# A change to a kernel

A Trainium2 kernel in Tile for eight cores. Each change is traced through the code before it is run; then its result is given, and at the end why.

## The inputs

From the reference program:

~~~python
kernel_name = 'mk_xattn_ffn_d1_seqx_r4_cf60b7'
~~~

The reference program's inputs, by name, type and shape, before any split over the cores:

~~~text
x: bfloat16 [16, 112, 256]
ctx_1024: bfloat16 [16, 375, 256]
L0_xattn_Wq: bfloat16 [256, 256]
L0_xattn_bq: bfloat16 [256]
L0_xattn_Wk: bfloat16 [256, 256]
L0_xattn_bk: bfloat16 [256]
L0_xattn_Wv: bfloat16 [256, 256]
L0_xattn_bv: bfloat16 [256]
L0_ffn_weight: bfloat16 [256, 256]
L0_ffn_gamma: bfloat16 [256]
L0_ffn_beta: bfloat16 [256]
~~~

## The kernel

This version passes the check below.

~~~python
import concourse.bass as bass
import numpy as np
import concourse.tile as tile
from concourse import mybir
from concourse.libnrt import (
    PhysicalAddress,
    get_dma_mask_from_physical,
    logical_to_physical_core_id,
)
F32 = mybir.dt.float32
BF = mybir.dt.bfloat16
HF = mybir.dt.float16
ALU = mybir.AluOpType
ACTF = mybir.ActivationFunctionType
AX = mybir.AxisListType
ET = mybir.EngineType
NB, S, D, T = 2, 112, 256, 375
TP, TC = 125, 3
EPS = 1e-5
ROUND = 1536.0
CORES = ("core_a", "core_b", "hbm")
HALF = ((0, 56), (56, 112))
def input_shard_spec():
    return {
        "x": (CORES, None, None),
        "ctx_1024": (CORES, None, None),
    }
def kernel(tc, ins, outs):
    with (
        tc.tile_pool(name="sb", bufs=1) as sb,
        tc.tile_pool(name="ps", bufs=1, space=bass.MemoryType.PSUM) as ps,
        tc.manual_schedule(engines={ET.PE, ET.Activation, ET.DVE, ET.Pool, ET.SP}),
    ):
        body(tc, ins, outs[0], sb, ps)
def body(tc, ins, out, sb, psum):
    nc = tc.nc
    x, ctx = ins["x"], ins["ctx_1024"]
    V, A, G, P, SP = nc.vector, nc.scalar, nc.gpsimd, nc.tensor, nc.sync
    def st(shape, dt, name):
        return sb.tile(shape, dt, name=name)
    xs = st([S, NB, D], BF, "xs")
    SP.dma_start(out=xs[:], in_=x.rearrange("b s d -> s b d"))
    wq = st([128, 2, D], BF, "wq")
    SP.dma_start(out=wq[:], in_=ins["L0_xattn_Wq"].rearrange("(p c) d -> p c d", c=2))
    wk = st([128, 2, D], BF, "wk")
    SP.dma_start(out=wk[:], in_=ins["L0_xattn_Wk"].rearrange("(p c) d -> p c d", c=2))
    cx = [st([TP, TC, D], BF, f"cx{b}") for b in range(NB)]
    SP.dma_start(out=cx[0][:], in_=ctx[0].rearrange("(p c) d -> p c d", c=TC))
    bq = st([128, 2], BF, "bq")
    SP.dma_start(out=bq[:], in_=ins["L0_xattn_bq"].rearrange("(p c) -> p c", c=2))
    wf = st([128, 2, D], BF, "wf")
    SP.dma_start(out=wf[:], in_=ins["L0_ffn_weight"].rearrange("(c p) d -> p c d", c=2))
    wv = st([128, 2, D], BF, "wv")
    SP.dma_start(out=wv[:], in_=ins["L0_xattn_Wv"].rearrange("(c p) d -> p c d", c=2))
    SP.dma_start(out=cx[1][:], in_=ctx[1].rearrange("(p c) d -> p c d", c=TC))
    rows = []
    for n in ("L0_xattn_bv", "L0_ffn_gamma", "L0_ffn_beta"):
        r = st([S, D], BF, n)
        SP.dma_start(out=r[:], in_=ins[n][:].unsqueeze(0).broadcast_to([S, D]))
        rows.append(r)
    bv, gam, bet = rows
    pid = SP.partition_id()
    A.preload_act_table_set("natural_log_exp_and_others")
    ones = st([128, 128], F32, "ones")
    V.memset(ones[:], 1.0)
    idf = st([128, 128], F32, "idf")
    V.memset(idf[:], 1.0)
    G.affine_select(out=idf[:], in_=idf[:], compare_op=ALU.is_equal, fill=0.0, base=0, pattern=[[-1, 128]], channel_multiplier=1)
    negr = st([128, S], HF, "negr")
    V.memset(negr[:], -ROUND)
    oneb = st([128, 1], BF, "oneb")
    V.memset(oneb[:], 1.0)
    sgn = st([128, 2, 2], BF, "sgn")
    for i, v in enumerate((-1.0, 1.0, 2.0, -2.0)):
        V.memset(sgn[:, i // 2, i % 2:i % 2 + 1], v)
    oneh = st([128, 1], HF, "oneh")
    V.memset(oneh[:], 1.0)
    r127 = st([1, 128], F32, "r127")
    V.memset(r127[:], 1.0 / 127.0)
    hi = float(np.float16(1.0 / 127.0))
    part = [st([1, 128], HF, f"part{i}") for i in range(2)]
    V.memset(part[0][:], hi)
    V.memset(part[1][:], 1.0 / 127.0 - hi)
    flr = st([1, 1], F32, "flr")
    V.memset(flr[:], 1e-8)
    mall = st([1, 16], HF, "mall")
    cst = st([128, 2], F32, "cst")
    V.memset(cst[:, 0:1], EPS)
    V.memset(cst[:, 1:2], EPS * EPS)
    thr = st([128, 128], F32, "thr")
    V.memset(thr[:], 0.7 / (D * D))
    idh = st([128, 128], HF, "idh")
    V.tensor_copy(out=idh[:], in_=idf[:])
    idb = st([128, 128], BF, "idb")
    V.tensor_copy(out=idb[:], in_=idf[:])
    def bank(i, shape, dt=F32):
        return psum.tile(shape, dt, name=f"bank{i}")
    def dummies(t, n):
        for _ in range(n):
            P.matmul(t, ones[:].bitcast(BF)[:, 0:128], ones[:].bitcast(BF), start=True, stop=True)
    dummies(bank(0, [128, 256])[:], 12)
    pM = [bank(1 + c, [128, D]) for c in range(2)]
    for c in range(2):
        for k in range(2):
            P.matmul(pM[c][:], wq[:, k, c * 128:(c + 1) * 128], wk[:, k], start=(k == 0), stop=(k == 1))
    psb = bank(7, [128, 512])
    st1 = [st([S, 6], F32, f"st1{b}") for b in range(NB)]
    mv1 = [st([S, 2], F32, f"mv1{b}") for b in range(NB)]
    ln1 = [st([S, 1], F32, f"ln1{b}") for b in range(NB)]
    r1 = [st([S, 1], F32, f"r1{b}") for b in range(NB)]
    xn = [st([S, D], HF, f"xn{b}") for b in range(NB)]
    xT = st([128, NB, 2, S], HF, "xT")
    M = [st([128, D], HF, f"M{c}") for c in range(2)]
    pxT = [bank(3 + b, [128, 2, S], HF) for b in range(NB)]
    def xstats(b):
        V.bn_stats(out=st1[b][:], in_=xs[:, b])
        V.bn_aggr(out=mv1[b][:], in_=st1[b][:])
        A.activation(out=ln1[b][:], in_=mv1[b][:, 1:2], func=ACTF.Ln, scale=1.0, bias=cst[:S, 0:1])
        A.activation(out=r1[b][:], in_=ln1[b][:], func=ACTF.Exp, scale=-0.5)
    def xnorm(b):
        V.tensor_scalar(out=xn[b][:], in0=xs[:, b], scalar1=mv1[b][:, 0:1], scalar2=r1[b][:], op0=ALU.subtract, op1=ALU.mult)
        for c in range(2):
            P.transpose(pxT[b][:, c], xn[b][:, c * 128:(c + 1) * 128], idh[:S, :S])
    xstats(0)
    xstats(1)
    xnorm(0)
    for c in range(2):
        for k in range(2):
            P.matmul(psb[:, c:c + 1], wk[:, k, c * 128:(c + 1) * 128], bq[:, k:k + 1], start=(k == 0), stop=(k == 1))
    A.copy(out=M[0][:], in_=pM[0][:])
    pc0 = [bank(5 + k, [128, TC, 128], BF) for k in range(2)]
    cT = [[st([128, TC, TP], HF, f"cT{b}{k}") for k in range(2)] for b in range(NB)]
    def ctxT(b, k, p):
        for c in range(TC):
            P.transpose(p[:, c, :TP], cx[b][:, c, k * 128:(k + 1) * 128], idb[:TP, :TP])
    def pc_evac(b, k, p, eng):
        if eng is A:
            A.copy(out=cT[b][k][:], in_=p[:, :, :TP])
        else:
            eng.tensor_copy(out=cT[b][k][:], in_=p[:, :, :TP])
    ctxT(0, 0, pc0[0])
    xnorm(1)
    A.copy(out=M[1][:], in_=pM[1][:])
    V.tensor_copy(out=xT[:, 0], in_=pxT[0][:])
    cb = st([128, 2], F32, "cb")
    V.tensor_copy(out=cb[:], in_=psb[:, 0:2])
    pc_evac(0, 0, pc0[0], A)
    V.tensor_copy(out=xT[:, 1], in_=pxT[1][:])
    pq = [bank(2 * b, [128, 2, S]) for b in range(NB)]
    qT = [st([128, 2, S], HF, f"qT{b}") for b in range(NB)]
    def queries(b):
        for c in range(2):
            for k in range(2):
                P.matmul(pq[b][:, c], M[k][:, c * 128:(c + 1) * 128], xT[:, b, k], start=(k == 0), stop=(k == 1))
    queries(0)
    ctxT(0, 1, pc0[1])
    V.tensor_tensor(out=qT[0][:], in0=pq[0][:], in1=cb[:].unsqueeze(2).broadcast_to([128, 2, S]), op=ALU.add)
    pc_evac(0, 1, pc0[1], V)
    pw = bank(1, [128, 2, D], BF)
    for k in range(2):
        for c in range(2):
            P.transpose(pw[:, k, c * 128:(c + 1) * 128], wv[:, c, k * 128:(k + 1) * 128], idb[:])
    queries(1)
    pc1 = [bank(3 + k, [128, TC, 128], BF) for k in range(2)]
    ctxT(1, 0, pc1[0])
    pr = [st([S, T], HF, f"P{b}") for b in range(NB)]
    nm = [st([S, 1], F32, f"nm{b}") for b in range(NB)]
    sm = [st([S, 1], F32, f"sm{b}") for b in range(NB)]
    rs = [st([S, 1], F32, f"rs{b}") for b in range(NB)]
    def scores(b, ps):
        for k in range(2):
            P.matmul(ps[:], qT[b][:, k], cT[b][k][:].rearrange("p c t -> p (c t)"), start=(k == 0), stop=(k == 1))
            if b == 1 and k == 0:
                P.matmul(psb[:, 6:8], thr[:], asum[:], start=True, stop=True)
    def rowmax(b, ps):
        V.tensor_reduce(out=nm[b][:], in_=ps[:], axis=AX.X, op=ALU.max, negate=True)
    def softmax(b, ps):
        A.activation(out=pr[b][:], in_=ps[:], func=ACTF.Exp, bias=nm[b][:], scale=1.0, accum_out=sm[b][:])
    wf1 = wf[:].rearrange("p c d -> p (c d)")
    rel = st([128, 2 * D], BF, "rel")
    G.tensor_scalar(out=rel[:], in0=wf1, scalar1=0.0, scalar2=None, op0=ALU.max)
    ps0 = bank(5, [S, T])
    scores(0, ps0)
    ctxT(1, 1, pc1[1])
    for j in range(8):
        P.matmul(psb[:, 4:6], (wf1, rel)[j // 4][:, j % 4 * 128:(j % 4 + 1) * 128], sgn[:, j // 4], start=(j == 0), stop=(j == 7))
    pc_evac(1, 0, pc1[0], V)
    wvT = st([128, 2, D], HF, "wvT")
    A.copy(out=wvT[:], in_=pw[:])
    for c in range(2):
        A.activation(out=qT[1][:, c], in_=pq[1][:, c], func=ACTF.Identity, bias=cb[:, c:c + 1])
    asum = st([128, 2], F32, "asum")
    A.copy(out=asum[:], in_=psb[:, 4:6])
    rowmax(0, ps0)
    pc_evac(1, 1, pc1[1], V)
    softmax(0, ps0)
    xb = st([S, NB, D], F32, "xb")
    for b in range(NB):
        G.tensor_tensor(out=xb[:, b], in0=xs[:, b], in1=bv[:], op=ALU.add)
    vv = [[st([TP, D], HF, f"v{b}{c}") for c in range(TC)] for b in range(NB)]
    def vmm(b, c, i):
        pv = bank(i, [TP, D])
        for k in range(2):
            P.matmul(pv[:], cT[b][k][:, c], wvT[:, k], start=(k == 0), stop=(k == 1))
        return pv
    def v_evac(b, c, pv, eng):
        if eng is A:
            A.copy(out=vv[b][c][:], in_=pv[:])
        else:
            eng.tensor_copy(out=vv[b][c][:], in_=pv[:])
    neg = st([128, 2 * D], HF, "neg")
    pos = st([128, 2 * D], HF, "pos")
    tw = st([128, 2 * D], HF, "tw")
    wt = st([128, 2 * D], BF, "wt")
    def probsT(b, i):
        pP = bank(i, [TP, TC, S], HF)
        for c in range(TC):
            P.transpose(pP[:, c], pr[b][:, c * TP:(c + 1) * TP], idh[:S, :S])
        return pP
    def attend(b, i):
        pa = bank(i, [S, D])
        for c in range(TC):
            P.matmul(pa[:], PT[b][:, c], vv[b][c][:], start=(c == 0), stop=(c == TC - 1))
        return pa
    pv00 = vmm(0, 0, 0)
    pv01 = vmm(0, 1, 1)
    ps1 = bank(6, [S, T])
    scores(1, ps1)
    pv02 = vmm(0, 2, 2)
    v_evac(0, 0, pv00, V)
    rowmax(1, ps1)
    v_evac(0, 1, pv01, A)
    dl = st([128, 1], F32, "dl")
    A.copy(out=dl[:], in_=psb[:, 6:7])
    G.tensor_scalar(out=pos[:], in0=wf1, scalar1=dl[:], scalar2=None, op0=ALU.is_gt)
    v_evac(0, 2, pv02, A)
    PT = [st([TP, TC, S], HF, f"PT{b}") for b in range(NB)]
    pP0 = probsT(0, 4)
    V.tensor_copy(out=PT[0][:], in_=pP0[:])
    V.reciprocal(out=rs[0][:], in_=sm[0][:])
    softmax(1, ps1)
    pv10 = vmm(1, 0, 3)
    pv11 = vmm(1, 1, 0)
    pv12 = vmm(1, 2, 1)
    pa0 = attend(0, 5)
    v_evac(1, 0, pv10, V)
    V.tensor_scalar(out=neg[:], in0=wf1, scalar1=psb[:, 7:8], scalar2=None, op0=ALU.is_lt)
    V.reciprocal(out=rs[1][:], in_=sm[1][:])
    G.tensor_tensor(out=tw[:], in0=pos[:], in1=neg[:], op=ALU.subtract)
    G.tensor_tensor(out=wt[:], in0=wf1, in1=tw[:], op=ALU.mult)
    v_evac(1, 1, pv11, A)
    v_evac(1, 2, pv12, A)
    pP1 = probsT(1, 2)
    A.copy(out=PT[1][:], in_=pP1[:])
    gb = st([128, 2, 2], F32, "gb")
    for i, r in enumerate((gam, bet)):
        for c in range(2):
            P.matmul(psb[:, 20 + 2 * i + c:21 + 2 * i + c], r[:, c * 128:(c + 1) * 128], idb[:S, 0:1], start=True, stop=True)
    A.copy(out=gb[:].rearrange("p i c -> p (i c)"), in_=psb[:, 20:24])
    pa1 = attend(1, 6)
    dummies(bank(3, [128, 256])[:], 4)
    x1 = [st([S, D], F32, f"x1{b}") for b in range(NB)]
    st2 = [st([S, 6], F32, f"st2{b}") for b in range(NB)]
    mv2 = [st([S, 2], F32, f"mv2{b}") for b in range(NB)]
    ln2 = [st([S, 1], F32, f"ln2{b}") for b in range(NB)]
    r2 = [st([S, 1], F32, f"r2{b}") for b in range(NB)]
    t1 = st([S, D], F32, "t1")
    z0 = st([S, D], HF, "z0")
    nmr = st([S, 1], F32, "nmr")
    y1 = st([S, D], HF, "y1")
    am = [st([128, 1], HF, f"am{b}") for b in range(NB)]
    yT = [st([128, 2, S], HF, f"yT{b}") for b in range(NB)]
    def resid(b, pa):
        V.scalar_tensor_tensor(out=x1[b][:], in0=pa[:], scalar=rs[b][:], in1=xb[:, b], op0=ALU.mult, op1=ALU.add)
        if b == 1:
            V.tensor_scalar(out=nmr[:], in0=mv2[0][:, 0:1], scalar1=r2[0][:], scalar2=-1.0, op0=ALU.mult, op1=ALU.mult)
        V.bn_stats(out=st2[b][:], in_=x1[b][:])
    def rstd(b):
        V.bn_aggr(out=mv2[b][:], in_=st2[b][:])
        A.activation(out=ln2[b][:], in_=mv2[b][:, 1:2], func=ACTF.Ln, scale=1.0 + EPS, bias=cst[:S, 1:2])
        A.activation(out=r2[b][:], in_=ln2[b][:], func=ACTF.Exp, scale=-0.5)
    resid(0, pa0)
    rstd(0)
    resid(1, pa1)
    A.activation(out=z0[:], in_=x1[0][:], func=ACTF.Identity, bias=nmr[:], scale=r2[0][:])
    for j in range(8):
        P.matmul(psb[:, 9:10], (pos, neg)[j // 4][:, j % 4 * 128:(j % 4 + 1) * 128], oneh[:], start=(j == 0), stop=(j == 7))
    pz = bank(4, [128, 2, S], HF)
    for c in range(2):
        P.transpose(pz[:, c], z0[:, c * 128:(c + 1) * 128], idh[:S, :S])
    ptw = bank(1, [128, 2, D], HF)
    for k in range(2):
        for c in range(2):
            P.transpose(ptw[:, k, c * 128:(c + 1) * 128], tw[:, c * D + k * 128:c * D + (k + 1) * 128], idh[:])
    dummies(bank(3, [128, 256])[:], 7)
    rstd(1)
    V.scalar_tensor_tensor(out=t1[:], in0=x1[1][:], scalar=mv2[1][:, 0:1], in1=gam[:], op0=ALU.subtract, op1=ALU.mult)
    for c in range(2):
        A.activation(out=yT[0][:, c], in_=pz[:, c], func=ACTF.Identity, bias=gb[:, 1, c:c + 1], scale=gb[:, 0, c:c + 1])
    V.scalar_tensor_tensor(out=y1[:], in0=t1[:], scalar=r2[1][:], in1=bet[:], op0=ALU.mult, op1=ALU.add)
    V.tensor_reduce(out=am[1][:S], in_=y1[:], axis=AX.X, op=ALU.max, apply_absolute_value=True)
    V.tensor_reduce(out=am[0][:], in_=yT[0][:], axis=AX.XY, op=ALU.max, apply_absolute_value=True)
    m1 = st([1, 2], HF, "m1")
    pm1 = bank(0, [1, S], HF)
    P.transpose(pm1[:], am[1][:S], idh[:S, :S])
    V.tensor_reduce(out=m1[:, 0:1], in_=pm1[:], axis=AX.X, op=ALU.max)
    pm0 = bank(5, [1, 128], HF)
    P.transpose(pm0[:], am[0][:], idh[:])
    V.tensor_reduce(out=m1[:, 1:2], in_=pm0[:], axis=AX.X, op=ALU.max)
    x2 = st([S, NB, D], BF, "x2")
    every = st([S, NB, 8, D], BF, "every")
    with tc.collective(replica_groups=[list(range(8))], shared_outs=[mall[:], every[:]], sems=5) as cc:
        inc = cc.remote_dma_broadcast_einops(mall[:], m1[:], remote_sem=cc.sems[0], repeat="R p f -> S p (R f)")
        cc.wait_inc(cc.sems[0], inc, acquire=[mall[:]])
        twT = st([128, 2, D], HF, "twT")
        A.copy(out=twT[:], in_=ptw[:])
        for j in range(4):
            P.matmul(psb[:, 8:9], wt[:, j * 128:(j + 1) * 128], oneb[:], start=(j == 0), stop=(j == 3))
        sums = st([128, 2], F32, "sums")
        V.tensor_copy(out=sums[:], in_=psb[:, 8:10])
        py = bank(2, [128, 2, S], HF)
        for c in range(2):
            P.transpose(py[:, c], y1[:, c * 128:(c + 1) * 128], idh[:S, :S])
        V.tensor_copy(out=yT[1][:], in_=py[:])
        po = [bank(3 + b, [S, D]) for b in range(NB)]
        for k in range(2):
            P.matmul(po[0][:], negr[:], twT[:, k], start=(k == 0), stop=False)
        P.matmul(psb[:, 256:258], ones[:], sums[:], start=True, stop=True)
        for k in range(2):
            P.matmul(po[1][:], negr[:], twT[:, k], start=(k == 0), stop=False)
        al = st([128, 3], F32, "al")
        V.tensor_scalar(out=al[:, 0:1], in0=psb[:, 257:258], scalar1=1.0, scalar2=None, op0=ALU.max)
        V.reciprocal(out=al[:, 1:2], in_=al[:, 0:1])
        V.tensor_tensor(out=al[:, 2:3], in0=al[:, 1:2], in1=psb[:, 256:257], op=ALU.mult)
        pg = bank(0, [128, 17])
        P.matmul(pg[:, 16:17], r127[:], flr[:], start=True, stop=True)
        for i in range(2):
            P.matmul(pg[:, 0:16], part[i][:], mall[:], start=(i == 0), stop=(i == 1))
        g = st([128, 3], F32, "g")
        V.tensor_reduce(out=g[:, 0:1], in_=pg[:], axis=AX.X, op=ALU.max)
        V.reciprocal(out=g[:, 2:3], in_=g[:, 0:1])
        q0 = [st([128, 2, S], HF, f"q0{b}") for b in range(NB)]
        q = [st([128, 2, S], HF, f"q{b}") for b in range(NB)]
        for b in range(NB):
            parts = (slice(0, 1), slice(1, 2)) if b == 0 else (slice(0, 2),)
            for p in parts:
                V.tensor_scalar(out=q0[b][:, p], in0=yT[b][:, p], scalar1=g[:, 2:3], scalar2=ROUND, op0=ALU.mult, op1=ALU.add)
            for p in parts:
                V.tensor_scalar(out=q[b][:, p], in0=q0[b][:, p], scalar1=ROUND + 127.0, scalar2=ROUND - 127.0, op0=ALU.min, op1=ALU.max)
            if b == 0:
                V.tensor_tensor(out=g[:, 1:2], in0=g[:, 0:1], in1=al[:, 2:3], op=ALU.mult)
            for k in range(2):
                P.matmul(po[b][:], q[b][:, k], twT[:, k], start=False, stop=(k == 1))
        for b in range(NB):
            V.scalar_tensor_tensor(out=x2[:, b], in0=po[b][:], scalar=g[:S, 1:2], in1=x1[b][:], op0=ALU.mult, op1=ALU.add)
        for arm in tc.SwitchCoreId([ET.Pool]):
            rank = arm.logical % 8
            base = arm.logical - rank
            dst = logical_to_physical_core_id(base, arm.node_id_4)
            pa_ = PhysicalAddress.from_phys(dst, node_id=arm.node_id_4)
            if rank == 0:
                total = 0
                for r in range(1, 8):
                    src = logical_to_physical_core_id(base + r, arm.node_id_4)
                    total += get_dma_mask_from_physical(src, dst).bit_count()
                for j in range(4):
                    b, (lo, hi) = j // 2, HALF[j % 2]
                    cc.wait_inc(cc.sems[1 + j], total, acquire=[every[lo:hi, b]])
            else:
                for j in range(4):
                    b, (lo, hi) = j // 2, HALF[j % 2]
                    cc.remote_dma(
                        every[lo:hi, b, rank], x2[lo:hi, b], remote_sem=cc.sems[1 + j],
                        pid=pa_.pnc, routing_id=pa_.rid,
                        dma_engine_mask=get_dma_mask_from_physical(arm.pa.phys, dst),
                    )
    ov = out.rearrange("(r b) s d -> s b r d", r=8)
    SP.dma_start(out=ov[:, :, 0], in_=x2[:], cond=(pid == 0))
    for j in range(4):
        b, (lo, hi) = j // 2, HALF[j % 2]
        SP.dma_start(out=ov[lo:hi, b, 1:8], in_=every[lo:hi, b, 1:8], cond=(pid == 0))
~~~

## The check

Each version is built for the chip and then run in the instruction-level simulator with its race detector on. The run must end, and the outputs must be finite and agree with the reference within bounds. A version can fail by a data race, a semaphore race, a deadlock, NaN or inf, wrong values, a read of memory that it has not written, or a refusal by the build. The simulator fills memory that was never written with NaN and refuses most reads of bytes that still belong to an earlier tile. Tile gives a tile its slot at its first write; tiles of one tag take their slots in the order in which the code first writes them, while other ready work may be reordered; a deadlock over slots is found when the kernel is built.

## Change 1, to the kernel above

~~~diff
--- before.py
+++ after.py
@@ -230,9 +230,10 @@
     v_evac(0, 0, pv00, V)
     rowmax(1, ps1)
     v_evac(0, 1, pv01, A)
-    dl = st([128, 1], F32, "dl")
-    A.copy(out=dl[:], in_=psb[:, 6:7])
-    G.tensor_scalar(out=pos[:], in0=wf1, scalar1=dl[:], scalar2=None, op0=ALU.is_gt)
+    dl = st([128, 2], F32, "dl")
+    A.copy(out=dl[:], in_=psb[:, 6:8])
+    G.tensor_scalar(out=pos[:], in0=wf1, scalar1=dl[:, 0:1], scalar2=None, op0=ALU.is_gt)
+    G.tensor_scalar(out=neg[:], in0=wf1, scalar1=dl[:, 1:2], scalar2=None, op0=ALU.is_lt)
     v_evac(0, 2, pv02, A)
     PT = [st([TP, TC, S], HF, f"PT{b}") for b in range(NB)]
     pP0 = probsT(0, 4)
@@ -244,36 +245,37 @@
     pv12 = vmm(1, 2, 1)
     pa0 = attend(0, 5)
     v_evac(1, 0, pv10, V)
-    V.tensor_scalar(out=neg[:], in0=wf1, scalar1=psb[:, 7:8], scalar2=None, op0=ALU.is_lt)
     V.reciprocal(out=rs[1][:], in_=sm[1][:])
     G.tensor_tensor(out=tw[:], in0=pos[:], in1=neg[:], op=ALU.subtract)
     G.tensor_tensor(out=wt[:], in0=wf1, in1=tw[:], op=ALU.mult)
     v_evac(1, 1, pv11, A)
     v_evac(1, 2, pv12, A)
-    pP1 = probsT(1, 2)
-    A.copy(out=PT[1][:], in_=pP1[:])
+    pP1 = bank(2, [TP, 2, S], HF)
+    pP2 = bank(4, [TP, S], HF)
+    for c in range(TC):
+        P.transpose(pP1[:, c] if c < 2 else pP2[:], pr[1][:, c * TP:(c + 1) * TP], idh[:S, :S])
+    A.copy(out=PT[1][:, 0:2], in_=pP1[:, 0:2])
+    pa1 = attend(1, 6)
     gb = st([128, 2, 2], F32, "gb")
     for i, r in enumerate((gam, bet)):
         for c in range(2):
             P.matmul(psb[:, 20 + 2 * i + c:21 + 2 * i + c], r[:, c * 128:(c + 1) * 128], idb[:S, 0:1], start=True, stop=True)
     A.copy(out=gb[:].rearrange("p i c -> p (i c)"), in_=psb[:, 20:24])
-    pa1 = attend(1, 6)
-    dummies(bank(3, [128, 256])[:], 4)
-    x1 = [st([S, D], F32, f"x1{b}") for b in range(NB)]
+    dummies(bank(3, [128, 256])[:], 6)
+    x1 = [st([S, D], HF, f"x1{b}") for b in range(NB)]
     st2 = [st([S, 6], F32, f"st2{b}") for b in range(NB)]
     mv2 = [st([S, 2], F32, f"mv2{b}") for b in range(NB)]
     ln2 = [st([S, 1], F32, f"ln2{b}") for b in range(NB)]
     r2 = [st([S, 1], F32, f"r2{b}") for b in range(NB)]
     t1 = st([S, D], F32, "t1")
     z0 = st([S, D], HF, "z0")
-    nmr = st([S, 1], F32, "nmr")
     y1 = st([S, D], HF, "y1")
     am = [st([128, 1], HF, f"am{b}") for b in range(NB)]
     yT = [st([128, 2, S], HF, f"yT{b}") for b in range(NB)]
     def resid(b, pa):
         V.scalar_tensor_tensor(out=x1[b][:], in0=pa[:], scalar=rs[b][:], in1=xb[:, b], op0=ALU.mult, op1=ALU.add)
-        if b == 1:
-            V.tensor_scalar(out=nmr[:], in0=mv2[0][:, 0:1], scalar1=r2[0][:], scalar2=-1.0, op0=ALU.mult, op1=ALU.mult)
+        if b == 0:
+            V.tensor_copy(out=PT[1][:, 2], in_=pP2[:])
         V.bn_stats(out=st2[b][:], in_=x1[b][:])
     def rstd(b):
         V.bn_aggr(out=mv2[b][:], in_=st2[b][:])
@@ -282,18 +284,18 @@
     resid(0, pa0)
     rstd(0)
     resid(1, pa1)
-    A.activation(out=z0[:], in_=x1[0][:], func=ACTF.Identity, bias=nmr[:], scale=r2[0][:])
+    rstd(1)
+    V.tensor_scalar(out=z0[:], in0=x1[0][:], scalar1=mv2[0][:, 0:1], scalar2=r2[0][:], op0=ALU.subtract, op1=ALU.mult)
+    pz = bank(2, [128, 2, S], HF)
+    for c in range(2):
+        P.transpose(pz[:, c], z0[:, c * 128:(c + 1) * 128], idh[:S, :S])
     for j in range(8):
         P.matmul(psb[:, 9:10], (pos, neg)[j // 4][:, j % 4 * 128:(j % 4 + 1) * 128], oneh[:], start=(j == 0), stop=(j == 7))
-    pz = bank(4, [128, 2, S], HF)
-    for c in range(2):
-        P.transpose(pz[:, c], z0[:, c * 128:(c + 1) * 128], idh[:S, :S])
     ptw = bank(1, [128, 2, D], HF)
     for k in range(2):
         for c in range(2):
             P.transpose(ptw[:, k, c * 128:(c + 1) * 128], tw[:, c * D + k * 128:c * D + (k + 1) * 128], idh[:])
-    dummies(bank(3, [128, 256])[:], 7)
-    rstd(1)
+    dummies(bank(3, [128, 256])[:], 3)
     V.scalar_tensor_tensor(out=t1[:], in0=x1[1][:], scalar=mv2[1][:, 0:1], in1=gam[:], op0=ALU.subtract, op1=ALU.mult)
     for c in range(2):
         A.activation(out=yT[0][:, c], in_=pz[:, c], func=ACTF.Identity, bias=gb[:, 1, c:c + 1], scale=gb[:, 0, c:c + 1])
@@ -318,7 +320,7 @@
             P.matmul(psb[:, 8:9], wt[:, j * 128:(j + 1) * 128], oneb[:], start=(j == 0), stop=(j == 3))
         sums = st([128, 2], F32, "sums")
         V.tensor_copy(out=sums[:], in_=psb[:, 8:10])
-        py = bank(2, [128, 2, S], HF)
+        py = bank(6, [128, 2, S], HF)
         for c in range(2):
             P.transpose(py[:, c], y1[:, c * 128:(c + 1) * 128], idh[:S, :S])
         V.tensor_copy(out=yT[1][:], in_=py[:])
~~~

### Trace

1. Hunks in diff order.
 - Hunk 1: `dl` grows to `[128, 2]`, the ScalarE copy takes `psb[:, 6:8]`, and GpSimd makes both `pos` and `neg` from it.
 - Hunk 2: the VectorE `neg` from `psb[:, 7:8]` goes. `probsT(1, 2)` is replaced by `pP1` (bank 2, two chunks) and `pP2` (bank 4, one chunk). One ScalarE copy writes `PT[1][:, 0:2]`. `attend(1, 6)` moves above the `gb` matmuls. Dummies in bank 3 go from 4 to 6. `x1` becomes fp16 and `nmr` goes. `resid(0, ...)` gains `V.tensor_copy(out=PT[1][:, 2], in_=pP2[:])`.
 - Hunk 3: `rstd(1)` moves up, `z0` is made by VectorE, `pz` moves to bank 2, the `psb[:, 9:10]` group follows the `pz` transposes, and dummies go from 7 to 3.
 - Hunk 4: `py` moves from bank 2 to bank 6.

2. `dl` and `neg`. Are columns 6 and 7 written before the copy? `scores(1, ps1)` runs `P.matmul(psb[:, 6:8], thr[:], asum[:], start=True, stop=True)` and stands earlier in the code, so the copy is ordered after it. GpSimd reads only `wf1` and `dl`, both in SBUF, so the rule that it cannot reach PSUM holds. `neg` is written before `tw` reads it, and both are GpSimd instructions on the same partitions per core. The scalars are `[128, 1]` slices in fp32. This closes on the `A.copy(out=dl[:], in_=psb[:, 6:8])` line.

3. Bank 4 and bank 2 at `pP1`/`pP2`. Bank 4 last held `pP0`, whose only reader is `V.tensor_copy(out=PT[0][:], in_=pP0[:])`, above. Bank 2 last held `pv02`, read by `v_evac(0, 2, pv02, A)`, above. The loop by hand:
 - c=0 writes `pP1[:, 0]` from `pr[1][:, 0:125]`.
 - c=1 writes `pP1[:, 1]` from `pr[1][:, 125:250]`.
 - c=2 writes `pP2[:]` from `pr[1][:, 250:375]`.
 Each output is `[125, 112]` in fp16, an even run of 224 bytes starting at a multiple of 4 bytes, which the transpose rule for 2-byte elements accepts. `pP1` uses 448 bytes of its 2 KiB bank. No fault in these writes.

4. Who writes `PT[1]`, and when is it read? `PT` is created as `st([TP, TC, S], HF, f"PT{b}")`, so `PT1` is its own tag in a pool of `bufs=1`. The writers of `PT1` in the changed code are:
 - `A.copy(out=PT[1][:, 0:2], in_=pP1[:, 0:2])`, chunks 0 and 1;
 - `V.tensor_copy(out=PT[1][:, 2], in_=pP2[:])`, chunk 2, inside `resid` under `if b == 0`.
 The reader is `attend(1, 6)`, whose loop is `P.matmul(pa[:], PT[b][:, c], vv[b][c][:], ...)` for c = 0, 1, 2.

5. The order in which these are traced. After the ScalarE copy the next line is `pa1 = attend(1, 6)`, a call that issues its three matmuls on the spot:
 - c=0 reads `PT[1][:, 0]`: written.
 - c=1 reads `PT[1][:, 1]`: written.
 - c=2 reads `PT[1][:, 2]`: no write has been issued yet.
 Only afterwards come the `gb` matmuls, the dummies, the definition of `resid`, and then `resid(0, pa0)`, which issues the chunk 2 copy.

6. Could tracking put the copy first anyway? Dependencies are recorded from the order of accesses, as instructions are issued. With the read first, the pair is write-after-read, so the VectorE copy is made to wait for the third matmul. The PE, VectorE and other queues are all named in `tc.manual_schedule`, so the matmul keeps its place in the PE queue too. The definition of `resid` in the source is no help, since its body runs only at the call.

7. What do those bytes hold? `PT1` has a slot of its own and neither writer above touches chunk 2 before the read, so 125 partitions × 112 fp16 values are never-written memory. The simulator has them as NaN. The third matmul of the group would put NaN into `pa1`, then into `x1[1]`. The read itself is the first event. It happens on every schedule and on all eight cores.

8. Deadlock along this path? VectorE: `resid(0)` waits for `pa0`, then its copy waits for the third `attend(1)` matmul. PE reaches that matmul after `vv[1]` is evacuated (VectorE for chunk 0, ScalarE for 1 and 2), all issued before. Bank 6 held `ps1`, whose readers `rowmax(1)` and `softmax(1)` are earlier. Nothing there waits on `resid(0)`, so no cycle stops the read from being reached.

9. `rstd(1)` and `z0`. VectorE runs `bn_aggr` of 1 and then `z0`, which waits for `r2[0]`. ScalarE runs Ln and Exp for 0 before those for 1. Ln for 1 needs only the VectorE `bn_aggr`, so no circular wait. `mv2[0]` and `r2[0]` are written before `z0`. Removing `nmr` leaves no reader of it.

10. Later banks. `pz` in bank 2 comes after `pP1`, whose only reader is the `PT[1][:, 0:2]` copy. `po[1]` in bank 4 comes after `pP2` is read in `resid(0)`. `py` in bank 6 comes after `pa1` is read in `resid(1, pa1)`. The `psb[:, 9:10]` group opens after the `gb` groups are finished, and no other open group shares bank 7 with it. All close on those reads.

11. fp16 `x1`. `bn_stats` already takes BF16 input in `xstats`, the new output is an elementwise result with no accumulator, and values after the residual are moderate. Rounding of about 2^-11 relative would not be the first thing met. Both SBUF inputs of the VectorE instructions start at partition 0, so the quadrant hazard in the Trainium skill's VectorE page does not arise.

12. Weighing. One certain fault stands: `attend(1, 6)` reads `PT[1][:, 2]` before its only writer, the copy in `resid(0, pa0)`. NaN in the output would be its consequence, so the cause, a read of never-written memory, ranks first and E second. Nothing found in the build rules comes earlier. Forecast: the run is expected to stop on that unwritten read.

Verdict before the run: it reads memory that it has not written, or goes out of bounds (chance of passing: 3 in 100).

### Result

The version read memory that it had not written, or went out of bounds.

~~~text
concourse.bass_interp.WorkerFailure: Worker process crashed during simulation: 1 (exit code 1), 2 (exit code 1), 3 (exit code 1), 4 (exit code 1), 5 (exit code 1), 6 (exit code 1), 7 (exit code 1), 8 (exit code 1)
Worker 1 raised RuntimeError: Attempt to read data for sbuf tensor PT1_326 (id: 76) accessed memory that's uninitialized
(The other workers' errors are in this exception's `raised`, and on stderr.)
~~~

## Trying a fix

Steps 5 and 7 already found this fault: the message's `PT1_326` is `PT[1]`, whose chunk 2 `attend(1, 6)` reads before `resid(0, pa0)` issues its only write. A repair must issue that write first; placing it beside the ScalarE copy keeps the early `attend(1, 6)` and the split evacuation.

~~~diff
--- before.py
+++ after.py
@@ -256,4 +256,5 @@
         P.transpose(pP1[:, c] if c < 2 else pP2[:], pr[1][:, c * TP:(c + 1) * TP], idh[:S, :S])
     A.copy(out=PT[1][:, 0:2], in_=pP1[:, 0:2])
+    V.tensor_copy(out=PT[1][:, 2], in_=pP2[:])
     pa1 = attend(1, 6)
     gb = st([128, 2, 2], F32, "gb")
@@ -275,6 +276,4 @@
     def resid(b, pa):
         V.scalar_tensor_tensor(out=x1[b][:], in0=pa[:], scalar=rs[b][:], in1=xb[:, b], op0=ALU.mult, op1=ALU.add)
-        if b == 0:
-            V.tensor_copy(out=PT[1][:, 2], in_=pP2[:])
         V.bn_stats(out=st2[b][:], in_=x1[b][:])
     def rstd(b):
~~~

All three chunks of `PT[1]` are now written before `attend(1, 6)` reads them. The VectorE copy waits only for the `pP2` transpose, which PE issues after `attend(0, 5)`; neither depends on later VectorE work, so no cycle arises. Banks 2 and 4 keep their order of use. The remaining risk is what the first fault hid: fp16 `x1` and the fp16 `z0` made by VectorE shift values slightly before the quantisation. That risk looks small. Chance of passing: 90 in 100.

The patched version passed the check.

The run confirms that issuing the chunk 2 copy before `attend(1, 6)` cures the fault in the simulator; the patched version was not run on a chip. The split evacuation and the early `attend(1, 6)` stay. Given up is the copy's place after the `x1[0]` write: in VectorE's queue `resid(0, pa0)` now stands behind a copy that waits for a batch 1 transpose. The change's other hunks passed only together, so none is proven alone.

## Why change 1 failed

The rule that decides the case is the check's own: a matmul's read of memory that the version has not written is refused, as the message shows here. Before the change, `A.copy(out=PT[1][:], in_=pP1[:])` wrote all three chunks ahead of `attend(1, 6)`.

A chip would be harmed too: by the code, the matmul would take stale SBUF bytes as probabilities for chunk 2 of batch 1, which is every third context position (3p + 2, 125 in all), since `cx` is loaded as "(p c) d -> p c d" (not run).

The trace in hindsight. Steps 4, 5 and 7 decided it, and they hold. Step 11's "moderate" values for fp16 `x1` rested on a guess; the patched version keeps fp16 `x1` and passes, which settles that for this check. The same pass shows the bank moves of `pz` and `py` and the GpSimd `neg` to be accepted together in the simulator. The run of the patched version showed no second fault.

To carry over. When a change splits one full write of a tile into parts, check that the write of each slice is issued before the first read of that slice. Where a write or a read stands inside a helper, count it at the call, not at the definition.
